# Narrow FFN chunks moved to plain float32 up-projection, with W1 packed beside W2 and b1

A Trainium2 kernel in raw Bass, reviewed for correctness before it was run.

## The reference

~~~python
import numpy as np
import jax
import jax.numpy as jnp
def _softmax(x, axis=-1):
    return jax.nn.softmax(x, axis=axis)
def _gelu(x):
    return jax.nn.gelu(x, approximate=True)
def _silu(x):
    return jax.nn.silu(x)
def _sigmoid(x):
    return jax.nn.sigmoid(x)
def _layernorm(x, axis=-1, eps=1e-05):
    m = jnp.mean(x, axis=axis, keepdims=True)
    v = jnp.var(x, axis=axis, keepdims=True)
    return (x - m) / jnp.sqrt(v + eps)
def _scatter_add(tgt, idx, src, axis=0):
    return tgt.at[idx].add(src)
def _segment_sum(src, seg, n):
    return jax.ops.segment_sum(src, seg, n)
kernel_name = 'mk_adj_ffn_d1_adj_r2_c822c0'
def setup_inputs(seed: int=0):
    np.random.seed(seed)
    _w = jnp.asarray
    def _rec_inputs():
        import jax
        import jax.numpy as jnp
        _gk = jax.random.key(seed)
        x = 7.22e-05 + 1 * jax.random.normal(jax.random.fold_in(_gk, 1), (128, 128, 128), jnp.float32)
        _a = jax.random.bernoulli(jax.random.fold_in(_gk, 2), 0.0625, (128, 128, 128))
        _a = jnp.logical_or(_a, jnp.swapaxes(_a, -1, -2))
        _a = jnp.logical_or(_a, jnp.eye(128, dtype=bool))
        _af = _a.astype(jnp.float32)
        _af = _af * jax.random.uniform(jax.random.fold_in(_gk, 3), (128, 128, 128), jnp.float32, 0.05, 1)
        adj = _af
        return (x, adj)
    x, adj = _rec_inputs()
    def _L0_gnn_setup():
        import jax, jax.numpy as jnp
        import numpy as np
        B, K, H = (32, 512, 128)
        LN_EPS = 1e-05
        def layer_norm(x, gamma, beta):
            mu = jnp.mean(x, axis=-1, keepdims=True)
            var = jnp.mean(jnp.square(x - mu), axis=-1, keepdims=True)
            return (x - mu) * jax.lax.rsqrt(var + LN_EPS) * gamma + beta
        key = jax.random.key(seed)
        k1, k2, k3, k4 = jax.random.split(key, 4)
        x = jax.random.normal(k1, (B, K, H), dtype=jnp.float32)
        adj = jax.random.uniform(k2, (B, K, K), dtype=jnp.float32)
        s = 1.0 / np.sqrt(H)
        W_rel = jax.random.normal(k3, (H, H), dtype=jnp.float32) * s
        b_rel = jnp.zeros((H,), dtype=jnp.float32)
        W_root = jax.random.normal(k4, (H, H), dtype=jnp.float32) * s
        ln_gamma = jnp.ones((H,), dtype=jnp.float32)
        ln_beta = jnp.zeros((H,), dtype=jnp.float32)
        return {'x': x, 'adj': adj, 'W_rel': W_rel, 'b_rel': b_rel, 'W_root': W_root, 'ln_gamma': ln_gamma, 'ln_beta': ln_beta}
    _L0_gnn_all = _L0_gnn_setup()
    _L0_gnn_in = {k: v for k, v in _L0_gnn_all.items() if k in ('W_rel', 'b_rel', 'W_root', 'ln_gamma', 'ln_beta')}
    del _L0_gnn_all
    def _L0_ffn_setup():
        import jax, jax.numpy as jnp
        import numpy as np
        B, S, D, E, H, K = (4, 2048, 128, 8, 256, 2)
        key = jax.random.key(seed)
        ks = jax.random.split(key, 6)
        x = jax.random.normal(ks[0], (B, S, D), jnp.float32)
        Wg = jax.random.normal(ks[1], (D, E), jnp.float32) * 0.02
        bg = jnp.zeros((E,), jnp.float32)
        W1 = jax.random.normal(ks[2], (E, D, H), jnp.float32) * 0.02
        b1 = jnp.zeros((E, H), jnp.float32)
        W2 = jax.random.normal(ks[3], (E, H, D), jnp.float32) * 0.02
        b2 = jnp.zeros((E, D), jnp.float32)
        return {'x': x, 'Wg': Wg, 'bg': bg, 'W1': W1, 'b1': b1, 'W2': W2, 'b2': b2}
    _L0_ffn_all = _L0_ffn_setup()
    _L0_ffn_in = {k: v for k, v in _L0_ffn_all.items() if k in ('Wg', 'bg', 'W1', 'b1', 'W2', 'b2')}
    del _L0_ffn_all
    return {'x': x, 'adj': adj, 'L0_gnn_W_rel': _L0_gnn_in['W_rel'], 'L0_gnn_b_rel': _L0_gnn_in['b_rel'], 'L0_gnn_W_root': _L0_gnn_in['W_root'], 'L0_gnn_ln_gamma': _L0_gnn_in['ln_gamma'], 'L0_gnn_ln_beta': _L0_gnn_in['ln_beta'], 'L0_ffn_Wg': _L0_ffn_in['Wg'], 'L0_ffn_bg': _L0_ffn_in['bg'], 'L0_ffn_W1': _L0_ffn_in['W1'], 'L0_ffn_b1': _L0_ffn_in['b1'], 'L0_ffn_W2': _L0_ffn_in['W2'], 'L0_ffn_b2': _L0_ffn_in['b2']}
def reference(x, adj, L0_gnn_W_rel, L0_gnn_b_rel, L0_gnn_W_root, L0_gnn_ln_gamma, L0_gnn_ln_beta, L0_ffn_Wg, L0_ffn_bg, L0_ffn_W1, L0_ffn_b1, L0_ffn_W2, L0_ffn_b2):
    import jax
    import jax.numpy as jnp
    def _L0_gnn_ref(x, adj, W_rel, b_rel, W_root, ln_gamma, ln_beta):
        import jax, jax.numpy as jnp
        import numpy as np
        B, K, H = (32, 512, 128)
        LN_EPS = 1e-05
        def layer_norm(x, gamma, beta):
            mu = jnp.mean(x, axis=-1, keepdims=True)
            var = jnp.mean(jnp.square(x - mu), axis=-1, keepdims=True)
            return (x - mu) * jax.lax.rsqrt(var + LN_EPS) * gamma + beta
        h = layer_norm(x, ln_gamma, ln_beta)
        agg = jnp.einsum('bij,bjh->bih', adj, h)
        conv = jnp.einsum('bkh,ho->bko', agg, W_rel) + b_rel + jnp.einsum('bkh,ho->bko', h, W_root)
        return x + jax.nn.relu(conv)
    def _L0_ffn_ref(x, Wg, bg, W1, b1, W2, b2):
        import jax, jax.numpy as jnp
        import numpy as np
        B, S, D, E, H, K = (4, 2048, 128, 8, 256, 2)
        Bv, Sv, Dv = x.shape
        gate_scores = x @ Wg + bg
        _, idx = jax.lax.top_k(gate_scores, K)
        mask = jax.nn.one_hot(idx, E, dtype=x.dtype).sum(axis=-2)
        xf = x.reshape(-1, Dv)
        mf = mask.reshape(-1, E)
        h = jax.nn.gelu(jnp.einsum('td,edh->teh', xf, W1) + b1[None], approximate=False)
        y = jnp.einsum('teh,ehd->ted', h, W2) + b2[None]
        out = jnp.einsum('ted,te->td', y, mf)
        return out.reshape(Bv, Sv, Dv)
    x = x + _L0_gnn_ref(_layernorm(x, axis=-1), adj, L0_gnn_W_rel, L0_gnn_b_rel, L0_gnn_W_root, L0_gnn_ln_gamma, L0_gnn_ln_beta)
    x = x + _L0_ffn_ref(_layernorm(x, axis=-1), L0_ffn_Wg, L0_ffn_bg, L0_ffn_W1, L0_ffn_b1, L0_ffn_W2, L0_ffn_b2)
    return x
_drawn_inputs = setup_inputs
def setup_inputs(seed=0):
    import zlib
    import numpy as np
    out = dict(_drawn_inputs(seed))
    spreads = {'L0_gnn_b_rel': (0.0, 0.299),
     'L0_gnn_ln_gamma': (1.0, 0.2),
     'L0_gnn_ln_beta': (0.0, 0.1),
     'L0_ffn_bg': (0.0, 0.1),
     'L0_ffn_b1': (0.0, 0.8),
     'L0_ffn_b2': (0.0, 0.1)}
    factors = {'L0_ffn_W1': 2.962}
    for name, (base, spread) in spreads.items():
        noise = np.random.default_rng([zlib.crc32(name.encode()), seed]).standard_normal(out[name].shape)
        drawn = base * np.exp(spread * noise) if base else spread * noise
        out[name] = jnp.asarray(drawn.astype(out[name].dtype))
    for name, factor in factors.items():
        out[name] = (out[name] * factor).astype(out[name].dtype)
    return out
~~~

## The kernel before

This version passed the check below.

Parts that the change does not touch are left out, as marked.

~~~python
from contextlib import ExitStack
import numpy as np
import concourse.bass as bass
from concourse import mybir
F32 = mybir.dt.float32
F32R = mybir.dt.float32r
BF16 = mybir.dt.bfloat16
U32 = mybir.dt.uint32
I32 = mybir.dt.int32
ALU = mybir.AluOpType
ACT = mybir.ActivationFunctionType
AX = mybir.AxisListType
P = 128
GRAPHS = 128
TOKENS = GRAPHS * P
UB = 4
UNITS = GRAPHS // UB
A_DEEP = 8
A_LOOPS = UNITS // A_DEEP
LOADS = 4
E = 8
HID = 256
HT = HID // P
EPS = 1e-5
PAIRS = [(a, b) for a in range(E) for b in range(a + 1, E)]
NG = len(PAIRS)
CJ = 2
C = CJ * P
REGION = C + TOKENS
HALVES = (TOKENS - NG) // P + NG
NARROW = NG + 1
WIDE = (HALVES - NARROW + 1) // 2
CHUNKS = WIDE + NARROW
BUFS = 4
C_DEEP = 3 * BUFS
C_LOOPS = NARROW // BUFS
LATE = C_DEEP * (C_LOOPS + 1) - CHUNKS
ROW = 132
ID, MEAN, VAR, RSTD = P, P + 1, P + 2, P + 3
PACK = HT * P + HT
BIG = 1e38
T_IDENT = 0
T_TRI = T_IDENT + P
T_W = T_TRI + P
T_CODE = T_W + E
T_BASE = T_CODE + NG
T_VALS = T_BASE + NG
T_PAIR = T_VALS + 5 * NG
T_SINGLE = T_PAIR + 1
T_SIZE = T_SINGLE + 1
T_ROW = T_SIZE + 1
T_COLS = T_ROW + CJ + 1
def tiles(k, q):
    return 1 if q % 3 == 1 and (not isinstance(k, int) or k > 0 or q >= C_DEEP - BUFS) else CJ
NARROW_CHUNKS = slice(C_DEEP - 2 - LATE, CHUNKS, 3)
def constants():
# ... lines 57 to 65 left out
    narrow = np.zeros(P, bool)
    narrow[NARROW_CHUNKS] = True
    assert narrow.sum() == NARROW == C_DEEP // 3 * C_LOOPS + 1 and 2 * WIDE + NARROW >= HALVES
    t[:, T_PAIR] = np.where(narrow, -1, np.cumsum(~narrow) - 1)
    t[:, T_SINGLE] = np.where(narrow, np.cumsum(narrow) - 1, -1)
    t[CHUNKS:, T_PAIR] = -1
    t[:, T_SIZE] = np.where(narrow, P, C)
    t[:, T_ROW:T_ROW + CJ] = CJ * np.arange(P)[:, None] + np.arange(CJ)
    t[:, T_ROW + CJ] = np.arange(P)
    ids = (np.arange(P)[:, None] + P * np.arange(GRAPHS)[None, :]).astype(np.uint32)
    pad = np.zeros((P, CJ * ROW), np.uint32)
    pad[:, ID::ROW] = TOKENS
    return t, ids, pad
def back(k, q, d, deep):
    return (k, q - d) if q >= d else (k - 1, q - d + deep)
def exists(k, q, d, deep, n):
    return not isinstance(k, int) or 0 <= deep * k + q - d < n
def unit(k, q, d=0):
    return exists(k, q, d, A_DEEP, UNITS)
def number(k, q):
    return C_DEEP * k + q - LATE
def chunk(k, q, d=0):
    return exists(k, q, LATE + d, C_DEEP, CHUNKS)
def scattered(k, q):
    if isinstance(k, int) and k == 0:
        return 16 * sum(tiles(0, i) for i in range(LATE + q % BUFS, q, BUFS))
    first = sum(tiles(0, i) for i in range(LATE + q % BUFS, C_DEEP, BUFS))
    body = sum(tiles(1, i) for i in range(0, C_DEEP, BUFS))
    return 16 * (first + body * (k - 1) + sum(tiles(1, i) for i in range(q % BUFS, q, BUFS)))
def build(nc, x, adj, W_rel, b_rel, W_root, gamma, beta, Wg, bg, W1, b1, W2, b2, table, ids, pad, out):
    rows_dram = nc.dram_tensor("rows_by_group", [NG * REGION, ROW], F32, kind="Internal").ap()
    with ExitStack() as ctx:
        def sb(name, shape, dt=F32):
            return ctx.enter_context(nc.sbuf_tensor(name, shape, dt))
        def sem(name):
            return ctx.enter_context(nc.semaphore(name))
        def sems(name, n):
            return [sem(f"{name}{i}") for i in range(n)]
        tab = sb("tab", [P, T_COLS])
        ident = tab[:, T_IDENT:T_IDENT + P]
        tok_ids = sb("tok_ids", [P, GRAPHS], U32)
        pad_rows = sb("pad_rows", [P, CJ * ROW], U32)
        tri = sb("tri", [P, P], BF16)
        tri_rest = sb("tri_rest", [P, P], BF16)
# ... lines 110 to 112 left out
        base_row = sb("base_row", [1, 2 * UB, NG])
        w_in = sb("w_in", [P, 2, P])
        w_gam = sb("w_gam", [P, 2, P])
        center = sb("center", [P, P])
        gam = sb("gam", [P, 1])
        bet = sb("bet", [P, 1])
        bet_mat = sb("bet_mat", [P, P])
        brel_b = sb("brel_b", [P, P])
        const_b = sb("const_b", [P, 2, P])
        part = sb("part", [P, 2, P])
        const_hml = sb("const_hml", [P, 3, 2, P], BF16)
        const_k = sb("const_k", [P, 2, P], BF16)
        wg_in = sb("wg_in", [P, E])
        wg = sb("wg", [P, E])
        bgb = sb("bgb", [P, E])
        w1_in = sb("w1_in", [P, E, HID])
        w1_hl = sb("w1_hl", [P, E, 2, HID], F32R)
        experts = sb("experts", [P, E, PACK])
        b2b = sb("b2b", [P, E, P])
        b2_pair = sb("b2_pair", [P, NG, P])
        xin = sb("xin", [P, LOADS, UB, P])
        ain = sb("ain", [P, LOADS, UB, P])
        st1 = sb("st1", [P, 2, UB, 6])
        mv1 = sb("mv1", [P, 2, UB, 2])
        var1 = sb("var1", [P, 2, 2, UB])
        std1 = sb("std1", [P, 2, 2, UB])
        rstd1 = sb("rstd1", [P, 4, 2, UB])
        xr_scale = sb("xr_scale", [P, 4, UB])
        bias = sb("bias", [P, 4, 2, UB])
        st2 = sb("st2", [P, 2, UB, 6])
        var2 = sb("var2", [P, 2, UB])
# ... lines 144 to 152 left out
        PB = 2 * UB
# ... lines 154 to 187 left out
        last_at = sb("last_at", [P, NG])
        near = sb("near", [P, NG])
        picked = sb("picked", [P, 5, NG])
        chunk_cols = sb("chunk_cols", [P, 5], I32)
        repeated = sb("repeated", [P, P])
        drop = sb("drop", [P, P, CJ])
        chunk_tab = sb("chunk_tab", [1, CHUNKS * 4], I32)
        rows = sb("rows", [P, BUFS, CJ, ROW])
        rows_u = rows[:, :, :, :].bitcast(U32)
        row_ids = sb("row_ids", [P, BUFS, CJ], U32)
        out_ids = sb("out_ids", [P, BUFS, CJ], U32)
        w1buf = sb("w1buf", [P, BUFS, 2, 2, HID], F32R)
        wbuf = sb("wbuf", [P, BUFS, 2, PACK])
        xs = sb("xs", [P, 2, CJ, P])
        xsT = sb("xsT", [P, 2, 2, C], F32R)
        xb = sb("xb", [P, BUFS, CJ, P])
        gT = sb("gT", [P, 2, 2, HT, C])
        ob = sb("ob", [P, BUFS, CJ, P])
        bank = [ctx.enter_context(nc.psum_tensor(f"bank{i}", [P, 512], F32)) for i in range(8)]
        def four(b):
            return b[:, :].rearrange("p (b c) -> p b c", b=UB)
        ps_a, ps_z, ps_x1, ps_p = four(bank[0]), four(bank[1]), four(bank[3]), four(bank[4])
        ps_c = [four(bank[2]), four(bank[5])]
        ps_g = bank[6][:, 0:PB * E].rearrange("p (b e) -> p b e", b=PB)
        ps_r = bank[7][:, 0:PB * NG].rearrange("p (b g) -> p b g", b=PB)
        ps_cb = bank[5][:, 0:2 * P].rearrange("p (w c) -> p w c", w=2)
        ps_wg = bank[6][:, 0:E]
        ps_xs = [bank[0][:, 0:C], bank[7][:, 0:C]]
        ps_h = [[bank[1 + 2 * t + s][:, :].rearrange("p (k c) -> p k c", k=HT) for s in range(2)] for t in range(2)]
        ps_y = [bank[5 + t][:, 0:C].rearrange("p (j c) -> p j c", j=CJ) for t in range(2)]
        s_tab = sem("tables_in")
        s_small = sem("small_weights_in")
        s_exp = sem("experts_in")
        s_pad = sem("padding_rows_out")
        s_ready = sem("constants_built")
# ... lines 223 to 225 left out
        s_ids_in = sem("token_ids_and_padding_rows_in")
        s_b2 = sem("b2_pairs_and_w1_parts_step")
        s_x = sems("x_in", LOADS)
        s_adj = sems("adj_in", LOADS)
# ... lines 230 to 266 left out
        s_rows = sems("rows_in", BUFS)
        s_w = sem("weights_copied")
        s_xs = sem("chunk_normed")
        s_xb = sem("rows_used")
        s_ids = sem("ids_taken")
        s_w2 = sem("second_weights_copied")
        s_psxs = sem("chunk_xT_in_psum")
        s_xsT = sem("chunk_xT_high_part_ready")
        s_xsL = sem("chunk_xT_low_part_ready")
        s_h = sem("hidden_in_psum")
        s_gel = sem("gelu_ready")
        s_y = sem("y_in_psum")
# ... lines 279 to 282 left out
        SMALL = 7
        EXPERT_LOADS = 2 + 2 * HT
        block = ctx.enter_context(nc.Block())
        @block.sync
        def _(sp):
            sp.dma_start(tab[:, :], table).then_inc(s_tab, 16)
            def load(k, q):
                m, n = q % LOADS, A_DEEP * k + q
                if unit(k, q, LOADS):
                    sp.wait_ge(s_xr, n + 1 - LOADS)
                    sp.wait_ge(s_xr_last, n + 1 - LOADS)
                    sp.wait_ge(s_psa, n + 1 - LOADS)
                sp.dma_start(xin[:, m], x[bass.ds(UB * A_DEEP * k + UB * q, UB)].rearrange("b p c -> p b c"))\
                    .then_inc(s_x[m], 16)
                sp.dma_start(ain[:, m], adj[bass.ds(UB * A_DEEP * k + UB * q, UB)].rearrange("b p c -> p b c"))\
                    .then_inc(s_adj[m], 16)
            for q in range(LOADS):
                load(0, q)
            sp.dma_start(b2b[:, :, :], b2[None, :, :].to_broadcast([P, E, P])).then_inc(s_exp, 16)
            sp.dma_start(w1_in[:, :, :], W1.rearrange("e d h -> d e h")).then_inc(s_exp, 16)
            for k in range(HT):
                sp.dma_start(experts[:, :, k * P:(k + 1) * P],
                             W2[:, k * P:(k + 1) * P, :].rearrange("e h d -> h e d")).then_inc(s_exp, 16)
                sp.dma_start(experts[:, :, HT * P + k], b1[:, k * P:(k + 1) * P].rearrange("e h -> h e"),
                             allow_slow_non_contiguous=True).then_inc(s_exp, 16)
            sp.dma_start(pad_rows[:, :], pad).then_inc(s_ids_in, 16)
            sp.dma_start(tok_ids[:, :], ids).then_inc(s_ids_in, 16)
            sp.wait_ge(s_ids_in, 32)
            padding = rows_dram.bitcast(U32).rearrange("(g r) c -> g r c", g=NG)[:, 0:C, :]\
                .rearrange("g (p j) c -> p g (j c)", j=CJ)
            some = NG // (A_DEEP - LOADS)
            for q in range(LOADS, A_DEEP):
                load(0, q)
                g = some * (q - LOADS)
                sp.dma_start(padding[:, g:g + some], pad_rows[:, None, :].to_broadcast([P, some, CJ * ROW]))\
                    .then_inc(s_pad, 16)
            with sp.Fori(1, A_LOOPS) as k:
                for q in range(A_DEEP):
                    load(k, q)
            sp.wait_ge(s_tbd, 1)
            sp.dma_start(chunk_tab[0:1, :].rearrange("o (c v) -> o c v", v=4), chunk_cols[0:CHUNKS, 0:4])\
                .then_inc(s_tbm, 16)
            sp.wait_ge(s_tbm, 16)
            sp.wait_ge(s_pad, 16 * (A_DEEP - LOADS))
            for q in range(A_DEEP):
                sp.wait_ge(s_scat[q], 16 * UB * A_LOOPS)
            def load_rows(k, q):
                n, m, size = number(k, q), q % BUFS, tiles(k, q) * P
                if chunk(k, q, BUFS):
                    sp.wait_ge(s_xb, n + 1 - BUFS)
                first = sp.value_load(chunk_tab[0:1, bass.ds(4 * n, 1)], min_val=0, max_val=NG * REGION - size)
                sp.dma_start(rows[:, m, 0:tiles(k, q)],
                             rows_dram[bass.ds(first, size)].rearrange("(p j) c -> p j c", j=tiles(k, q)))\
                    .then_inc(s_rows[m], 16)
            for q in range(LATE, C_DEEP):
                load_rows(0, q)
            with sp.Fori(1, C_LOOPS + 1) as k:
                for q in range(C_DEEP):
                    load_rows(k, q)
            for m in range(BUFS):
                sp.wait_ge(s_out[m], scattered(C_LOOPS + 1, m))
        @block.gpsimd
        def _(pool):
            pool.memset(ones[:, :], 1.0).then_inc(s_ready, 1)
            pool.memset(ones_row[:, :], 1.0).then_inc(s_ready, 1)
            pool.memset(ones_f[:, :], 1.0).then_inc(s_ready, 1)
            pool.memset(zero_g[:, :], 0.0).then_inc(s_ready, 1)
            pool.wait_ge(s_exp, 16 * EXPERT_LOADS)
            g = 0
            for a in range(E - 1):
                n = E - 1 - a
                pool.tensor_tensor(b2_pair[:, g:g + n], b2b[:, a:a + 1].to_broadcast([P, n, P]), b2b[:, a + 1:E],
                                   ALU.add)
                g += n
            pool.tensor_copy(w1_hl[:, :, 0], w1_in[:, :, :]).then_inc(s_b2, 1)
            pool.wait_ge(s_b2, 1)
            pool.tensor_tensor(w1_hl[:, :, 1], w1_in[:, :, :], w1_hl[:, :, 0].bitcast(F32), ALU.subtract)\
                .then_inc(s_b2, 1)
            pool.wait_ge(s_ids_in, 32)
            def scatter(k, q):
                n, pair = A_DEEP * k + q, A_DEEP // 2 * k + q // 2
                if unit(k, q, A_DEEP):
                    pool.wait_ge(s_scat[q], 16 * UB * k)
                pool.sem_inc(s_turn_pool, 1)
                pool.tensor_copy(row_u[:, q, :, ID], tok_ids[:, bass.ds(UB * A_DEEP * k + UB * q, UB)])\
                    .then_inc(s_rid, 1)
                pool.wait_ge(s_rid, n + 1)
                pool.wait_ge(s_pos, pair + 1)
                pool.sem_inc(s_turn_pool, 1)
                for b in range(UB):
                    g = UB * (q % 2) + b
                    pool.indirect_dma_start(rows_dram,
                                            bass.IndirectOffsetOnAxis(ap=pos[:, q // 2, g:g + 1], axis=0),
                                            row[:, q, b], None).then_inc(s_scat[q], 16)
            for q in range(A_DEEP):
                scatter(0, q)
            with pool.Fori(1, A_LOOPS) as k:
                for q in range(A_DEEP):
                    scatter(k, q)
            def scatter_out(k, q):
                m = q % BUFS
                pool.wait_ge(s_ob, number(k, q) + 1)
                pool.sem_inc(s_turn_pool, 1)
                for j in range(tiles(k, q)):
                    pool.indirect_dma_start(out, bass.IndirectOffsetOnAxis(ap=out_ids[:, m, j:j + 1], axis=0),
                                            ob[:, m, j], None, bounds_check=TOKENS - 1, oob_is_err=False)\
                        .then_inc(s_out[m], 16)
            for q in range(LATE, C_DEEP):
                scatter_out(0, q)
            with pool.Fori(1, C_LOOPS + 1) as k:
                for q in range(C_DEEP):
                    scatter_out(k, q)
        @block.scalar
        def _(act):
# ... lines 397 to 403 left out
            def adj_transposed(k, q):
                n, t = A_DEEP * k + q, q % 2
                act.wait_ge(s_psa, n + 1)
                if unit(k, q, 2):
                    act.wait_ge(s_conv, n - 1)
                act.activation(aT[:, t], ps_a, ACT.Copy).then_inc(s_aT, 1)
            def products_copied(k, q):
                n, t = A_DEEP * k + q, q % 2
                act.wait_ge(s_pspr, n + 1)
                if unit(k, q, 2):
                    act.wait_ge(s_conv, n - 1)
                act.activation(pr[:, t], ps_p, ACT.Copy).then_inc(s_pr, 1)
            def normed(k, q):
                n, t = A_DEEP * k + q, q % 2
# ... lines 418 to 420 left out
                for b in range(UB):
                    last = act.activation(z[:, t, b], xin[:, q % LOADS, b], ACT.Identity,
                                          bias=bias[:, q % 4, 1, b:b + 1], scale=rstd1[:, q % 4, 1, b:b + 1])
                last.then_inc(s_z, 1)
            def z_transposed(k, q):
                n, t = A_DEEP * k + q, q % 2
                act.wait_ge(s_psz, n + 1)
                if unit(k, q, 2):
                    act.wait_ge(s_conv, n - 1)
                act.activation(zT[:, t], ps_z, ACT.Copy).then_inc(s_zT, 1)
            def x1_transposed(k, q):
                n, t = A_DEEP * k + q, q % 2
                act.wait_ge(s_psx1, n + 1)
                if unit(k, q, 2):
                    act.wait_ge(s_gate, n - 1)
                act.activation(x1T[:, t], ps_x1, ACT.Copy).then_inc(s_x1T, 1)
            def residual(k, q):
                n, t = A_DEEP * k + q, q % 2
                if unit(k, q, 2):
                    act.wait_ge(s_x1, n - 1)
                for b in range(UB - 1):
                    last = act.activation(xr[:, t, b], xin[:, q % LOADS, b], ACT.Identity,
                                          bias=bias[:, q % 4, 0, b:b + 1], scale=xr_scale[:, q % 4, b:b + 1])
                last.then_inc(s_xr, 1)
            def stds1(k, q):
# ... lines 446 to 463 left out
                    if unit(k, q, 1):
                        z_transposed(*back(k, q, 1, A_DEEP))
                    if unit(k, q):
                        stds1(k, q)
                    if unit(k, q, 2):
                        residual(*back(k, q, 2, A_DEEP))
            slots(0)
            with act.Fori(1, A_LOOPS) as k:
                slots(k)
            slots(A_LOOPS)
            def second_weights(k, q):
                n, m = number(k, q), q % BUFS
                if chunk(k, q, BUFS):
                    act.wait_ge(s_y, n + 1 - BUFS)
                e = act.value_load(chunk_tab[0:1, bass.ds(4 * n + 2, 1)], min_val=0, max_val=E - 1)
                act.activation(w1buf[:, m, 1], w1_hl[:, bass.ds(e, 1)].rearrange("p o w c -> p (o w) c"), ACT.Copy)
                act.activation(wbuf[:, m, 1], experts[:, bass.ds(e, 1)].rearrange("p o c -> p (o c)"), ACT.Copy)\
                    .then_inc(s_w2, 1)
            def chunk_xT(k, q):
                n, t, size = number(k, q), q % 2, tiles(k, q) * P
                act.wait_ge(s_psxs, n + 1)
                if chunk(k, q, 2):
                    act.wait_ge(s_h, n - 1)
                act.activation(xsT[:, t, 0, 0:size], ps_xs[t][:, 0:size], ACT.Copy).then_inc(s_xsT, 1)
            def gelus(k, q):
                n, t, m, size = number(k, q), q % 2, q % BUFS, tiles(k, q) * P
                act.wait_ge(s_w, n + 1)
                act.wait_ge(s_h, n + 1)
                if chunk(k, q, 2):
                    act.wait_ge(s_y, n - 1)
                for s in range(2):
                    for h in range(HT):
                        last = act.activation(gT[:, t, s, h, 0:size], ps_h[t][s][:, h, 0:size], ACT.Gelu,
                                              bias=wbuf[:, m, s, HT * P + h:HT * P + h + 1])
                last.then_inc(s_gel, 1)
            def chunk_slots(k):
                for q in range(C_DEEP):
                    if chunk(k, q):
                        second_weights(k, q)
                        chunk_xT(k, q)
                    if chunk(k, q, 1):
                        gelus(*back(k, q, 1, C_DEEP))
            act.activation(gelu_warm[:, :], zero_g[:, 0:1], ACT.Gelu)
            act.wait_ge(s_tbm, 16)
            act.wait_ge(s_exp, 16 * EXPERT_LOADS)
            act.wait_ge(s_b2, 2)
            chunk_slots(0)
            with act.Fori(1, C_LOOPS + 1) as k:
                chunk_slots(k)
            chunk_slots(C_LOOPS + 1)
        @block.vector
        def _(dve):
            dve.wait_ge(s_tab, 16)
            dve.wait_ge(s_ready, 4)
            dve.tensor_copy(tri[:, :], tab[:, T_TRI:T_TRI + P]).then_inc(s_setup, 1)
# ... lines 519 to 527 left out
            def fold_constants():
# ... lines 529 to 534 left out
                dve.wait_ge(s_const, 4)
                dve.tensor_tensor(part[:, :, :], const_b[:, :, :], const_hml[:, 0], ALU.subtract).then_inc(s_const, 1)
                dve.wait_ge(s_const, 5)
                dve.tensor_copy(const_hml[:, 1], part[:, :, :]).then_inc(s_const, 1)
                dve.wait_ge(s_const, 6)
                dve.tensor_tensor(part[:, :, :], part[:, :, :], const_hml[:, 1], ALU.subtract).then_inc(s_const, 1)
                dve.wait_ge(s_const, 7)
                dve.tensor_copy(const_hml[:, 2], part[:, :, :]).then_inc(s_const, 1)
# ... lines 543 to 587 left out
            def last_residual(k, q):
                m, b = q % 4, UB - 1
                dve.wait_ge(s_coef, A_DEEP * k + q + 1)
                dve.tensor_scalar(xr[:, q % 2, b], xin[:, q % LOADS, b], xr_scale[:, m, b:b + 1],
                                  bias[:, m, 0, b:b + 1], ALU.mult, ALU.add).then_inc(s_xr_last, 1)
            def stats2(k, q, b):
                if b == 0:
# ... lines 595 to 611 left out
            TOP_STEPS = 12
# ... lines 613 to 733 left out
            STEPS = 0
# ... lines 735 to 743 left out
            dve.wait_ge(s_cnt, UNITS // 2)
            step(dve.tensor_tensor(cnt[:, :], ps_r[:, 0], base, ALU.subtract))
            step(dve.tensor_scalar(cnt_up[:, :], cnt[:, :], float(P - 1), None, ALU.add))
            dve.tensor_scalar(halves_i[:, 0], cnt_up[:, :], C.bit_length() - 1, None, ALU.logical_shift_right)
# ... lines 748 to 752 left out
            step(last)
            dve.tensor_tensor(c_beg[:, :, :], c_end[:, :, :], halves[:, :, :], ALU.subtract)
            step(dve.tensor_scalar(over[:, :], narrow_no, c_end[:, 1, NG - 1:NG], None, ALU.subtract))
            dve.tensor_scalar(is_over[:, :], over[:, :], 0.0, None, ALU.is_ge)
            step(dve.tensor_scalar(over_i[:, :], over[:, :], 0.0, None, ALU.max))
# ... lines 758 to 765 left out
            for w, no in ((0, pair_no[:, :]), (1, narrow_no)):
                dve.tensor_scalar(in_beg[:, w], c_beg[:, w], no, None, ALU.is_le)
                dve.tensor_scalar(in_end[:, w], c_end[:, w], no, None, ALU.is_gt)
            dve.tensor_scalar(at_both[:, 0], c_beg[:, 0], pair_at[:, :], -float(C), ALU.subtract, ALU.mult)
            dve.tensor_scalar(at_both[:, 1], halves[:, 0], float(C), None, ALU.mult)
            step(dve.tensor_scalar(last_at[:, :], cnt[:, :], tab[:, T_SIZE:T_SIZE + 1], None, ALU.subtract))
            step(dve.tensor_tensor(in_both[:, :, :], in_beg[:, :, :], in_end[:, :, :], ALU.mult))
            dve.tensor_tensor(in_g[:, :], in_both[:, 0], in_both[:, 1], ALU.add)
            step(dve.tensor_tensor(at_both[:, :, :], at_both[:, :, :], in_both[:, :, :], ALU.mult))
            step(dve.tensor_tensor(at[:, :], at_both[:, 0], at_both[:, 1], ALU.add))
            step(dve.tensor_tensor(near[:, :], at[:, :], last_at[:, :], ALU.min))
            dve.tensor_tensor(vals[:, 4], at[:, :], near[:, :], ALU.subtract)
            step(dve.tensor_tensor(vals[:, 0], near[:, :], base, ALU.add))
            step(dve.tensor_tensor(picked[:, :, :], vals, in_g[:, None, :].to_broadcast([P, 5, NG]), ALU.mult))
# ... lines 780 to 783 left out
            dve.wait_ge(s_repb, 1)
            dve.tensor_tensor(drop[:, :, :], tab[:, None, T_ROW:T_ROW + CJ].to_broadcast([P, P, CJ]),
                              bank[0][:, 0:P, None].to_broadcast([P, P, CJ]), ALU.is_lt).then_inc(s_rep, 1)
            dve.wait_ge(s_rep, 2)
            dve.tensor_tensor(drop[:, NARROW_CHUNKS, 0],
                              tab[:, T_ROW + CJ:T_ROW + CJ + 1].to_broadcast([P, NARROW]),
                              bank[0][:, NARROW_CHUNKS], ALU.is_lt).then_inc(s_rep, 1)
            dve.wait_ge(s_rep, 3)
            dve.tensor_scalar(drop[:, :, :], drop[:, :, :], float(TOKENS), None, ALU.mult).then_inc(s_rep, 1)
            dve.wait_ge(s_rep, 4)
            dve.wait_ge(s_tbm, 16)
            dve.wait_ge(s_b2, 2)
            def value(n, v, top):
                return dve.value_load(chunk_tab[0:1, bass.ds(4 * n + v, 1)], min_val=0, max_val=top)
            def prepare(k, q, e, g):
                n, t, m, nt = number(k, q), q % 2, q % BUFS, tiles(k, q)
                if chunk(k, q, BUFS):
                    dve.wait_ge(s_y, n + 1 - BUFS)
                dve.tensor_copy(w1buf[:, m, 0], w1_hl[:, bass.ds(e, 1)].rearrange("p o w c -> p (o w) c"))
                dve.tensor_copy(wbuf[:, m, 0], experts[:, bass.ds(e, 1)].rearrange("p o c -> p (o c)"))\
                    .then_inc(s_w, 1)
                dve.wait_ge(s_rows[m], 16 * (C_DEEP // BUFS * k + q // BUFS + 1 - LATE // BUFS))
                if chunk(k, q, 2):
                    dve.wait_ge(s_psxs, n - 1)
                for j in range(nt):
                    last = dve.tensor_scalar(xs[:, t, j], rows[:, m, j, 0:P], rows[:, m, j, MEAN:MEAN + 1],
                                             rows[:, m, j, RSTD:RSTD + 1], ALU.subtract, ALU.mult)
                last.then_inc(s_xs, 1)
                if chunk(k, q, BUFS):
                    dve.wait_ge(s_ob, n + 1 - BUFS)
                dve.tensor_tensor(row_ids[:, m, 0:nt], rows_u[:, m, 0:nt, ID],
                                  drop[:, bass.ds(n, 1), 0:nt].rearrange("p o j -> p (o j)"), ALU.add)\
                    .then_inc(s_ids, 1)
                dve.tensor_tensor(xb[:, m, 0:nt], rows[:, m, 0:nt, 0:P],
                                  b2_pair[:, bass.ds(g, 1)].to_broadcast([P, nt, P]), ALU.add).then_inc(s_xb, 1)
            def low_part(k, q):
                n, t, size = number(k, q), q % 2, tiles(k, q) * P
                dve.wait_ge(s_xsT, n + 1)
                dve.tensor_tensor(xsT[:, t, 1, 0:size], ps_xs[t][:, 0:size], xsT[:, t, 0, 0:size].bitcast(F32),
                                  ALU.subtract).then_inc(s_xsL, 1)
            def finish(k, q):
                n, t, m, nt = number(k, q), q % 2, q % BUFS, tiles(k, q)
                dve.wait_ge(s_y, n + 1)
                if chunk(k, q, BUFS):
                    dve.wait_ge(s_out[m], scattered(k, q))
                dve.wait_ge(s_ids, n + 1)
                dve.tensor_copy(out_ids[:, m, 0:nt], row_ids[:, m, 0:nt])
                dve.wait_ge(s_xb, n + 1)
                dve.tensor_tensor(ob[:, m, 0:nt], ps_y[t][:, 0:nt], xb[:, m, 0:nt], ALU.add).then_inc(s_ob, 1)
            def chunk_slots(k):
                for q in range(C_DEEP):
                    if chunk(k, q):
                        e, g = value(number(k, q), 1, E - 1), value(number(k, q), 3, NG - 1)
                    if chunk(k, q, 4):
                        finish(*back(k, q, 4, C_DEEP))
                    if chunk(k, q):
                        prepare(k, q, e, g)
                    if chunk(k, q, 1):
                        low_part(*back(k, q, 1, C_DEEP))
            chunk_slots(0)
            with dve.Fori(1, C_LOOPS + 1) as k:
# ... lines 845 to 847 left out
        def _(pe):
# ... lines 849 to 864 left out
            def products(k, q):
# ... lines 866 to 869 left out
                else:
                    pe.wait_ge(s_const, 11)
                pe.matmul(ps_p, ones[:, :], const_k[:, 0, None, :].to_broadcast([P, UB, P]), start=True, stop=False,
                          skip_group_check=True)
                for b in range(UB):
                    last = pe.matmul(ps_p[:, b], zT[:, t, b], w_gam[:, 0], start=False, stop=b == UB - 1,
                                     skip_group_check=True)
                last.then_inc(s_pspr, 1)
            def conv(k, q):
                n, t = A_DEEP * k + q, q % 2
                if unit(k, q, 2):
                    pe.wait_ge(s_x1, n - 1)
                pe.matmul(ps_c[t], ones[:, :], const_k[:, 1, None, :].to_broadcast([P, UB, P]), start=True, stop=False,
                          skip_group_check=True)
                pe.wait_ge(s_zT, n + 1)
# ... lines 885 to 901 left out
            def gates(k, q):
# ... lines 903 to 906 left out
                for b in range(UB):
                    last = pe.matmul(ps_g[:, UB * t + b], x1T[:, t, b], wg[:, :], start=True, stop=True)
                last.then_inc(s_gate, 1)
            def ranks(pair):
                pe.wait_ge(s_hot, pair + 1)
                last = pe.matmul(ps_r, tri[:, :], onehot[:, :, :], start=False, stop=False, skip_group_check=True)
                for b in range(PB - 1):
                    m = PB - 1 - b
                    last = pe.matmul(ps_r[:, b + 1:PB], ones[:, :], onehot[:, b:b + 1].to_broadcast([P, m, NG]),
                                     start=False, stop=False, skip_group_check=True)
                last.then_inc(s_rank, 1)
            def counts(pair):
                pe.wait_ge(s_rread, pair + 1)
                pe.matmul(ps_r, tri_rest[:, :], onehot[:, :, :], start=False, stop=False, skip_group_check=True)
                for b in range(1, PB):
                    last = pe.matmul(ps_r[:, 0:b], ones[:, :], onehot[:, b:b + 1].to_broadcast([P, b, NG]),
                                     start=False, stop=False, skip_group_check=True)
                last.then_inc(s_cnt, 1)
            def slots(k):
                for q in range(A_DEEP):
# ... lines 927 to 929 left out
                    if unit(k, q, 3):
                        x1_transposes(*back(k, q, 3, A_DEEP))
                    if q % 2 == 0 and unit(k, q, 6):
                        ranks(pair)
                    if unit(k, q, 1):
                        z_transposes(*back(k, q, 1, A_DEEP))
                    if q % 2 == 1 and unit(k, q, 7):
                        counts(pair)
                    if unit(k, q, 3):
# ... lines 939 to 945 left out
            pe.wait_ge(s_setup, 6)
            pe.matmul(ps_r, ones_row[:, :], base_row[:, :, :], start=True, stop=False, skip_group_check=True)
            pe.matmul(ps_cb, bet_mat[:, :], w_in[:, :, :], start=True, stop=True)
            pe.matmul(ps_wg, center[:, :], wg_in[:, :], start=True, stop=True).then_inc(s_fold, 1)
            slots(0)
            with pe.Fori(1, A_LOOPS) as k:
                slots(k)
            slots(A_LOOPS)
            pe.wait_ge(s_rep, 1)
            pe.matmul(bank[0][:, 0:P], ones_f[:, :], repeated[:, :], start=True, stop=True).then_inc(s_repb, 1)
            def chunk_transpose(k, q):
                n, t, nt = number(k, q), q % 2, tiles(k, q)
                pe.wait_ge(s_xs, n + 1)
                if chunk(k, q, 2):
                    pe.wait_ge(s_xsL, n - 1)
                for j in range(nt):
                    last = pe.transpose(ps_xs[t][:, j * P:(j + 1) * P], xs[:, t, j], ident)
                last.then_inc(s_psxs, 1)
            def up(k, q):
                n, t, m, size = number(k, q), q % 2, q % BUFS, tiles(k, q) * P
                pe.wait_ge(s_w, n + 1)
                pe.wait_ge(s_w2, n + 1)
                pe.wait_ge(s_xsL, n + 1)
                if chunk(k, q, 2):
                    pe.wait_ge(s_gel, n - 1)
                for s in range(2):
                    for h in range(HT):
                        for w, v in ((0, 0), (0, 1), (1, 0)):
                            last = pe.matmul(ps_h[t][s][:, h, 0:size], w1buf[:, m, s, w, h * P:(h + 1) * P],
                                             xsT[:, t, v, 0:size], start=w + v == 0, stop=w == 1)
                last.then_inc(s_h, 1)
            def down(k, q):
                n, t, m, nt = number(k, q), q % 2, q % BUFS, tiles(k, q)
                pe.wait_ge(s_gel, n + 1)
                if chunk(k, q, 2):
                    pe.wait_ge(s_ob, n - 1)
                for j in range(nt):
                    for s in range(2):
                        for h in range(HT):
                            last = pe.matmul(ps_y[t][:, j], gT[:, t, s, h, j * P:(j + 1) * P],
                                             wbuf[:, m, s, h * P:(h + 1) * P],
                                             start=s + h == 0, stop=s + h == HT)
                last.then_inc(s_y, 1)
            def chunk_slots(k):
                for q in range(C_DEEP):
                    if chunk(k, q):
                        chunk_transpose(k, q)
                    if chunk(k, q, 1):
                        up(*back(k, q, 1, C_DEEP))
                    if chunk(k, q, 2):
                        down(*back(k, q, 2, C_DEEP))
            chunk_slots(0)
            with pe.Fori(1, C_LOOPS + 1) as k:
                chunk_slots(k)
            chunk_slots(C_LOOPS + 1)
INPUTS = ["x", "adj", "L0_gnn_W_rel", "L0_gnn_b_rel", "L0_gnn_W_root", "L0_gnn_ln_gamma", "L0_gnn_ln_beta",
          "L0_ffn_Wg", "L0_ffn_bg", "L0_ffn_W1", "L0_ffn_b1", "L0_ffn_W2", "L0_ffn_b2"]
def kernel(**inputs):
# ... lines 1004 to 1011 left out
    for name, a in named:
        arrays[f"in_{name}"] = a
        args.append(nc.dram_tensor(f"in_{name}", a.shape, _mybir.dt.from_np(a.dtype), kind="ExternalInput").ap())
    out = nc.dram_tensor("out_rows", (TOKENS, P), _mybir.dt.float32, kind="ExternalOutput").ap()
    build(nc, *args, out)
    r = _run(nc, [arrays], core_ids=[0])
    return r.results[0]["out_rows"].reshape(GRAPHS, P, P)
~~~

## The change

One-tile chunks no longer need the split of W1 and x into high and low float32r parts. They run one float32 matmul per hidden half on W1 itself, which now sits in `experts` and travels in `wbuf`. Two-tile chunks keep the three-term float32r product and skip the W1 columns when weights are copied. This removes the ScalarE copy of x for narrow chunks and the `w1buf` copies on both ScalarE and VectorE.

~~~diff
--- before.py
+++ after.py
@@ -32,13 +32,14 @@
 WIDE = (HALVES - NARROW + 1) // 2
 CHUNKS = WIDE + NARROW
 BUFS = 4
 C_DEEP = 3 * BUFS
+LEFT_OUT = {CJ: HID, 1: 0}
 C_LOOPS = NARROW // BUFS
 LATE = C_DEEP * (C_LOOPS + 1) - CHUNKS
 ROW = 132
 ID, MEAN, VAR, RSTD = P, P + 1, P + 2, P + 3
-PACK = HT * P + HT
+PACK = HID + HT * P + HT
 BIG = 1e38
 T_IDENT = 0
 T_TRI = T_IDENT + P
 T_W = T_TRI + P
@@ -85,8 +86,13 @@
 def number(k, q):
     return C_DEEP * k + q - LATE
 def chunk(k, q, d=0):
     return exists(k, q, LATE + d, C_DEEP, CHUNKS)
+def wide_chunks(k, q):
+    if isinstance(k, int) and k == 0:
+        return sum(tiles(0, i) == CJ for i in range(LATE, q + 1))
+    body = sum(tiles(1, i) == CJ for i in range(C_DEEP))
+    return wide_chunks(0, C_DEEP - 1) + body * (k - 1) + sum(tiles(1, i) == CJ for i in range(q + 1))
 def scattered(k, q):
     if isinstance(k, int) and k == 0:
         return 16 * sum(tiles(0, i) for i in range(LATE + q % BUFS, q, BUFS))
     first = sum(tiles(0, i) for i in range(LATE + q % BUFS, C_DEEP, BUFS))
@@ -124,9 +130,8 @@
         const_k = sb("const_k", [P, 2, P], BF16)
         wg_in = sb("wg_in", [P, E])
         wg = sb("wg", [P, E])
         bgb = sb("bgb", [P, E])
-        w1_in = sb("w1_in", [P, E, HID])
         w1_hl = sb("w1_hl", [P, E, 2, HID], F32R)
         experts = sb("experts", [P, E, PACK])
         b2b = sb("b2b", [P, E, P])
         b2_pair = sb("b2_pair", [P, NG, P])
@@ -199,8 +204,9 @@
         w1buf = sb("w1buf", [P, BUFS, 2, 2, HID], F32R)
         wbuf = sb("wbuf", [P, BUFS, 2, PACK])
         xs = sb("xs", [P, 2, CJ, P])
         xsT = sb("xsT", [P, 2, 2, C], F32R)
+        xsT_narrow = sb("xsT_narrow", [P, P])
         xb = sb("xb", [P, BUFS, CJ, P])
         gT = sb("gT", [P, 2, 2, HT, C])
         ob = sb("ob", [P, BUFS, CJ, P])
         bank = [ctx.enter_context(nc.psum_tensor(f"bank{i}", [P, 512], F32)) for i in range(8)]
@@ -298,13 +304,13 @@
                     .then_inc(s_adj[m], 16)
             for q in range(LOADS):
                 load(0, q)
             sp.dma_start(b2b[:, :, :], b2[None, :, :].to_broadcast([P, E, P])).then_inc(s_exp, 16)
-            sp.dma_start(w1_in[:, :, :], W1.rearrange("e d h -> d e h")).then_inc(s_exp, 16)
+            sp.dma_start(experts[:, :, 0:HID], W1.rearrange("e d h -> d e h")).then_inc(s_exp, 16)
             for k in range(HT):
-                sp.dma_start(experts[:, :, k * P:(k + 1) * P],
+                sp.dma_start(experts[:, :, HID + k * P:HID + (k + 1) * P],
                              W2[:, k * P:(k + 1) * P, :].rearrange("e h d -> h e d")).then_inc(s_exp, 16)
-                sp.dma_start(experts[:, :, HT * P + k], b1[:, k * P:(k + 1) * P].rearrange("e h -> h e"),
+                sp.dma_start(experts[:, :, HID + HT * P + k], b1[:, k * P:(k + 1) * P].rearrange("e h -> h e"),
                              allow_slow_non_contiguous=True).then_inc(s_exp, 16)
             sp.dma_start(pad_rows[:, :], pad).then_inc(s_ids_in, 16)
             sp.dma_start(tok_ids[:, :], ids).then_inc(s_ids_in, 16)
             sp.wait_ge(s_ids_in, 32)
@@ -353,11 +359,11 @@
                 n = E - 1 - a
                 pool.tensor_tensor(b2_pair[:, g:g + n], b2b[:, a:a + 1].to_broadcast([P, n, P]), b2b[:, a + 1:E],
                                    ALU.add)
                 g += n
-            pool.tensor_copy(w1_hl[:, :, 0], w1_in[:, :, :]).then_inc(s_b2, 1)
+            pool.tensor_copy(w1_hl[:, :, 0], experts[:, :, 0:HID]).then_inc(s_b2, 1)
             pool.wait_ge(s_b2, 1)
-            pool.tensor_tensor(w1_hl[:, :, 1], w1_in[:, :, :], w1_hl[:, :, 0].bitcast(F32), ALU.subtract)\
+            pool.tensor_tensor(w1_hl[:, :, 1], experts[:, :, 0:HID], w1_hl[:, :, 0].bitcast(F32), ALU.subtract)\
                 .then_inc(s_b2, 1)
             pool.wait_ge(s_ids_in, 32)
             def scatter(k, q):
                 n, pair = A_DEEP * k + q, A_DEEP // 2 * k + q // 2
@@ -475,17 +481,20 @@
                 n, m = number(k, q), q % BUFS
                 if chunk(k, q, BUFS):
                     act.wait_ge(s_y, n + 1 - BUFS)
                 e = act.value_load(chunk_tab[0:1, bass.ds(4 * n + 2, 1)], min_val=0, max_val=E - 1)
-                act.activation(w1buf[:, m, 1], w1_hl[:, bass.ds(e, 1)].rearrange("p o w c -> p (o w) c"), ACT.Copy)
-                act.activation(wbuf[:, m, 1], experts[:, bass.ds(e, 1)].rearrange("p o c -> p (o c)"), ACT.Copy)\
+                skip = LEFT_OUT[tiles(k, q)]
+                if skip:
+                    act.activation(w1buf[:, m, 1], w1_hl[:, bass.ds(e, 1)].rearrange("p o w c -> p (o w) c"), ACT.Copy)
+                act.activation(wbuf[:, m, 1, skip:PACK],
+                               experts[:, bass.ds(e, 1), skip:PACK].rearrange("p o c -> p (o c)"), ACT.Copy)\
                     .then_inc(s_w2, 1)
             def chunk_xT(k, q):
-                n, t, size = number(k, q), q % 2, tiles(k, q) * P
+                n, t = number(k, q), q % 2
                 act.wait_ge(s_psxs, n + 1)
                 if chunk(k, q, 2):
                     act.wait_ge(s_h, n - 1)
-                act.activation(xsT[:, t, 0, 0:size], ps_xs[t][:, 0:size], ACT.Copy).then_inc(s_xsT, 1)
+                act.activation(xsT[:, t, 0], ps_xs[t], ACT.Copy).then_inc(s_xsT, 1)
             def gelus(k, q):
                 n, t, m, size = number(k, q), q % 2, q % BUFS, tiles(k, q) * P
                 act.wait_ge(s_w, n + 1)
                 act.wait_ge(s_h, n + 1)
@@ -493,14 +502,15 @@
                     act.wait_ge(s_y, n - 1)
                 for s in range(2):
                     for h in range(HT):
                         last = act.activation(gT[:, t, s, h, 0:size], ps_h[t][s][:, h, 0:size], ACT.Gelu,
-                                              bias=wbuf[:, m, s, HT * P + h:HT * P + h + 1])
+                                              bias=wbuf[:, m, s, PACK - HT + h:PACK - HT + h + 1])
                 last.then_inc(s_gel, 1)
             def chunk_slots(k):
                 for q in range(C_DEEP):
                     if chunk(k, q):
                         second_weights(k, q)
+                    if chunk(k, q) and tiles(k, q) == CJ:
                         chunk_xT(k, q)
                     if chunk(k, q, 1):
                         gelus(*back(k, q, 1, C_DEEP))
             act.activation(gelu_warm[:, :], zero_g[:, 0:1], ACT.Gelu)
@@ -798,11 +808,13 @@
             def prepare(k, q, e, g):
                 n, t, m, nt = number(k, q), q % 2, q % BUFS, tiles(k, q)
                 if chunk(k, q, BUFS):
                     dve.wait_ge(s_y, n + 1 - BUFS)
-                dve.tensor_copy(w1buf[:, m, 0], w1_hl[:, bass.ds(e, 1)].rearrange("p o w c -> p (o w) c"))
-                dve.tensor_copy(wbuf[:, m, 0], experts[:, bass.ds(e, 1)].rearrange("p o c -> p (o c)"))\
-                    .then_inc(s_w, 1)
+                skip = LEFT_OUT[nt]
+                if skip:
+                    dve.tensor_copy(w1buf[:, m, 0], w1_hl[:, bass.ds(e, 1)].rearrange("p o w c -> p (o w) c"))
+                dve.tensor_copy(wbuf[:, m, 0, skip:PACK],
+                                experts[:, bass.ds(e, 1), skip:PACK].rearrange("p o c -> p (o c)")).then_inc(s_w, 1)
                 dve.wait_ge(s_rows[m], 16 * (C_DEEP // BUFS * k + q // BUFS + 1 - LATE // BUFS))
                 if chunk(k, q, 2):
                     dve.wait_ge(s_psxs, n - 1)
                 for j in range(nt):
@@ -816,12 +828,18 @@
                     .then_inc(s_ids, 1)
                 dve.tensor_tensor(xb[:, m, 0:nt], rows[:, m, 0:nt, 0:P],
                                   b2_pair[:, bass.ds(g, 1)].to_broadcast([P, nt, P]), ALU.add).then_inc(s_xb, 1)
             def low_part(k, q):
-                n, t, size = number(k, q), q % 2, tiles(k, q) * P
-                dve.wait_ge(s_xsT, n + 1)
-                dve.tensor_tensor(xsT[:, t, 1, 0:size], ps_xs[t][:, 0:size], xsT[:, t, 0, 0:size].bitcast(F32),
-                                  ALU.subtract).then_inc(s_xsL, 1)
+                n, t = number(k, q), q % 2
+                if tiles(k, q) < CJ:
+                    dve.wait_ge(s_psxs, n + 1)
+                    if chunk(k, q, 3):
+                        dve.wait_ge(s_h, n - 2)
+                    dve.tensor_copy(xsT_narrow[:, :], ps_xs[t][:, 0:P]).then_inc(s_xsL, 1)
+                    return
+                dve.wait_ge(s_xsT, wide_chunks(k, q))
+                dve.tensor_tensor(xsT[:, t, 1], ps_xs[t], xsT[:, t, 0].bitcast(F32), ALU.subtract)\
+                    .then_inc(s_xsL, 1)
             def finish(k, q):
                 n, t, m, nt = number(k, q), q % 2, q % BUFS, tiles(k, q)
                 dve.wait_ge(s_y, n + 1)
                 if chunk(k, q, BUFS):
@@ -961,19 +979,23 @@
                 for j in range(nt):
                     last = pe.transpose(ps_xs[t][:, j * P:(j + 1) * P], xs[:, t, j], ident)
                 last.then_inc(s_psxs, 1)
             def up(k, q):
-                n, t, m, size = number(k, q), q % 2, q % BUFS, tiles(k, q) * P
+                n, t, m = number(k, q), q % 2, q % BUFS
                 pe.wait_ge(s_w, n + 1)
                 pe.wait_ge(s_w2, n + 1)
                 pe.wait_ge(s_xsL, n + 1)
                 if chunk(k, q, 2):
                     pe.wait_ge(s_gel, n - 1)
                 for s in range(2):
                     for h in range(HT):
+                        if tiles(k, q) < CJ:
+                            last = pe.matmul(ps_h[t][s][:, h, 0:P], wbuf[:, m, s, h * P:(h + 1) * P],
+                                             xsT_narrow[:, :], start=True, stop=True)
+                            continue
                         for w, v in ((0, 0), (0, 1), (1, 0)):
-                            last = pe.matmul(ps_h[t][s][:, h, 0:size], w1buf[:, m, s, w, h * P:(h + 1) * P],
-                                             xsT[:, t, v, 0:size], start=w + v == 0, stop=w == 1)
+                            last = pe.matmul(ps_h[t][s][:, h], w1buf[:, m, s, w, h * P:(h + 1) * P],
+                                             xsT[:, t, v], start=w + v == 0, stop=w == 1)
                 last.then_inc(s_h, 1)
             def down(k, q):
                 n, t, m, nt = number(k, q), q % 2, q % BUFS, tiles(k, q)
                 pe.wait_ge(s_gel, n + 1)
@@ -982,9 +1004,9 @@
                 for j in range(nt):
                     for s in range(2):
                         for h in range(HT):
                             last = pe.matmul(ps_y[t][:, j], gT[:, t, s, h, j * P:(j + 1) * P],
-                                             wbuf[:, m, s, h * P:(h + 1) * P],
+                                             wbuf[:, m, s, HID + h * P:HID + (h + 1) * P],
                                              start=s + h == 0, stop=s + h == HT)
                 last.then_inc(s_y, 1)
             def chunk_slots(k):
                 for q in range(C_DEEP):
~~~

## The check

The check is the build for the chip, then a run in the instruction-level simulator with its race detector on. The run must end, and the outputs must be finite and agree with the reference within bounds. The ways it can end:

A. it passes
B. a data race: two accesses to the same memory (SBUF, PSUM or DRAM) that nothing orders, a PSUM bank conflict among them
C. a semaphore race: a wait that different increments can meet, or an increment or clear that is not ordered with a wait and can change what the wait sees
D. deadlock or hang: instructions wait on each other for ever, whether the build finds the cycle, the simulator stops, or the run times out
E. NaN or inf turns up in an output or on the way
F. wrong values: finite, but they differ from the reference by more than the check allows
G. a read of memory that was never written or still holds another tile's data, or an access out of bounds
H. the build refuses the kernel: no space, an operand or instruction that the hardware rules do not allow, or a check of the builder such as low-precision accumulation
I. the chip stops the program with an error

## The review, before the run

Sizes: NG=28, HALVES=155, NARROW=29, WIDE=63, CHUNKS=92, C_DEEP=12, C_LOOPS=7, LATE=4. Narrow chunks are q=10 in trip 0 and q=1, 4, 7, 10 in trips 1 to 7. Their numbers are 6, 9, ..., 90, always three apart.

**`s_xsT` counts.** ScalarE now increments it only for wide chunks, and `low_part` waits on `wide_chunks(k, q)`.
- `wide_chunks(0, 11)` is 7 and the body adds 8 per trip.
- Chunk 8 (k=1, q=0) gives 8, and chunks 0..8 hold one narrow, so 8 is right. Chunk 20 (k=2, q=0) gives 16, and 21−5=16.
- Across the back edge, `(k-1, 11)` at k=1 gives 7−8+8=7, right for chunk 7. The final call `(7, 11)` gives 63=WIDE.
- The symbolic form matches that of `scattered`, which already builds. No other wait on `s_xsT` is shown.

**`s_xsL`, `s_h`, `s_w`, `s_w2`.** Each still rises once per chunk in both branches, so every `n + 1` wait keeps its meaning.

**`xsT_narrow` (one buffer).** VectorE writes it and PE `up` reads it after `pe.wait_ge(s_xsL, n + 1)`. The previous reader is `up(n-3)`, covered by `dve.wait_ge(s_h, n - 2)`. The first use, n=6, waits for 4. PE issues `up(n-3)` before `chunk_transpose(n)`, so this wait adds no cycle.

**`xsT`.** ScalarE waits `s_h >= n-1`, so `up(n-2)` and all earlier `up` calls are done, also when n−2 was narrow. VectorE inherits that order through `s_xsT`.

**`ps_xs` in banks 0 and 7.** A narrow chunk is read by VectorE only, after `s_psxs`. `chunk_transpose(n+2)` waits `s_xsL >= n+1`. For a wide chunk ScalarE reads, then VectorE reads after `s_xsT`. No two engines meet in the bank. A narrow read covers only the 128 columns that were transposed.

**`wbuf` and `w1buf`.** Both writers wait `s_y >= n-3`. `down(n-4)` follows `up(n-4)` on PE and follows `gelus(n-4)` through `s_gel`, so all readers of the slot are finished. A wide chunk leaves W1 columns 0:256 of `wbuf` stale or unwritten and never reads them. A narrow chunk does not read `w1buf`.

**Layout.** PACK=514: W1 at 0:256, W2 at 256:512, b1 at 512:514. The loads, the bias `PACK - HT + h`, `down` and the narrow `up` all agree. W1 has d on partitions, as lhsT needs. `s_exp` still receives six loads, equal to EXPERT_LOADS, before GpSimd reads `experts`.

**PSUM groups.** Each narrow matmul has start and stop set. The second half's start clears bits of the same bank but not data, as the Trainium skill's "PSUM — Partial Sum Buffer" states, and the first half is already complete. Float32 operands are the same kind `down` uses.

**Trip boundaries.** `back` crosses a loop edge only into q>=8, where `tiles` agrees for k=0 and symbolic k. Narrow `low_part` and `up` run one slot later at q<=11, in the same trip. All start-up chunks 0 to 5 are wide, so the hand-over from the first phase is unchanged.

**Numerics.** Narrow chunks become plain float32 and wide ones keep their arithmetic.

**SBUF space.** `experts` gains the 8 KiB that `w1_in` gave up; `wbuf` grows by 8 KiB and `xsT_narrow` adds 0.5 KiB. Visible tensors plus a guess for hidden ones come to roughly 193 KiB per partition. The Trainium skill's "SBUF — State Buffer" puts about 208 KiB as usable.

**Least trusted place.** `experts[:, bass.ds(e, 1), skip:PACK].rearrange("p o c -> p (o c)")` merges a size-1 dim of step 514 with 258 columns. The existing `drop[:, bass.ds(n, 1), 0:nt].rearrange("p o j -> p (o j)")` with nt=1 also merges dims whose steps do not chain, and it built. That, with the space estimate, leaves a small chance of a refusal.

Chances: A 89, B 2, C 1, D 1, E 0.5, F 1.5, G 1, H 3.5, I 0.5.

Forecast: A

## The result

The version passed the check.

## An earlier try

An earlier version of this change failed with a semaphore race:

~~~text
SemaphoreRace: Activation (I-1861) increments semaphore 172:chunk_xT_high_part_ready from 6 to 7 and is not ordered after DVE (I-4053)'s wait for it >= 6, which can be met by Activation (I-1836) (incremented it to 6) and also by this update: on hardware the wait may pass after either.
~~~

From that version to this one:

~~~diff
--- before.py
+++ after.py
@@ -81,18 +81,23 @@
     return (k, q - d) if q >= d else (k - 1, q - d + deep)
 def exists(k, q, d, deep, n):
     return not isinstance(k, int) or 0 <= deep * k + q - d < n
 def unit(k, q, d=0):
     return exists(k, q, d, A_DEEP, UNITS)
 def number(k, q):
     return C_DEEP * k + q - LATE
 def chunk(k, q, d=0):
     return exists(k, q, LATE + d, C_DEEP, CHUNKS)
+def wide_chunks(k, q):
+    if isinstance(k, int) and k == 0:
+        return sum(tiles(0, i) == CJ for i in range(LATE, q + 1))
+    body = sum(tiles(1, i) == CJ for i in range(C_DEEP))
+    return wide_chunks(0, C_DEEP - 1) + body * (k - 1) + sum(tiles(1, i) == CJ for i in range(q + 1))
 def scattered(k, q):
     if isinstance(k, int) and k == 0:
         return 16 * sum(tiles(0, i) for i in range(LATE + q % BUFS, q, BUFS))
     first = sum(tiles(0, i) for i in range(LATE + q % BUFS, C_DEEP, BUFS))
     body = sum(tiles(1, i) for i in range(0, C_DEEP, BUFS))
     return 16 * (first + body * (k - 1) + sum(tiles(1, i) for i in range(q % BUFS, q, BUFS)))
 def build(nc, x, adj, W_rel, b_rel, W_root, gamma, beta, Wg, bg, W1, b1, W2, b2, table, ids, pad, out):
     rows_dram = nc.dram_tensor("rows_by_group", [NG * REGION, ROW], F32, kind="Internal").ap()
     with ExitStack() as ctx:
@@ -479,21 +484,18 @@
                 e = act.value_load(chunk_tab[0:1, bass.ds(4 * n + 2, 1)], min_val=0, max_val=E - 1)
                 skip = LEFT_OUT[tiles(k, q)]
                 if skip:
                     act.activation(w1buf[:, m, 1], w1_hl[:, bass.ds(e, 1)].rearrange("p o w c -> p (o w) c"), ACT.Copy)
                 act.activation(wbuf[:, m, 1, skip:PACK],
                                experts[:, bass.ds(e, 1), skip:PACK].rearrange("p o c -> p (o c)"), ACT.Copy)\
                     .then_inc(s_w2, 1)
             def chunk_xT(k, q):
                 n, t = number(k, q), q % 2
-                if tiles(k, q) < CJ:
-                    act.sem_inc(s_xsT, 1)
-                    return
                 act.wait_ge(s_psxs, n + 1)
                 if chunk(k, q, 2):
                     act.wait_ge(s_h, n - 1)
                 act.activation(xsT[:, t, 0], ps_xs[t], ACT.Copy).then_inc(s_xsT, 1)
             def gelus(k, q):
                 n, t, m, size = number(k, q), q % 2, q % BUFS, tiles(k, q) * P
                 act.wait_ge(s_w, n + 1)
                 act.wait_ge(s_h, n + 1)
                 if chunk(k, q, 2):
@@ -501,18 +503,19 @@
                 for s in range(2):
                     for h in range(HT):
                         last = act.activation(gT[:, t, s, h, 0:size], ps_h[t][s][:, h, 0:size], ACT.Gelu,
                                               bias=wbuf[:, m, s, PACK - HT + h:PACK - HT + h + 1])
                 last.then_inc(s_gel, 1)
             def chunk_slots(k):
                 for q in range(C_DEEP):
                     if chunk(k, q):
                         second_weights(k, q)
+                    if chunk(k, q) and tiles(k, q) == CJ:
                         chunk_xT(k, q)
                     if chunk(k, q, 1):
                         gelus(*back(k, q, 1, C_DEEP))
             act.activation(gelu_warm[:, :], zero_g[:, 0:1], ACT.Gelu)
             act.wait_ge(s_tbm, 16)
             act.wait_ge(s_exp, 16 * EXPERT_LOADS)
             act.wait_ge(s_b2, 2)
             chunk_slots(0)
             with act.Fori(1, C_LOOPS + 1) as k:
@@ -827,19 +830,19 @@
                                   b2_pair[:, bass.ds(g, 1)].to_broadcast([P, nt, P]), ALU.add).then_inc(s_xb, 1)
             def low_part(k, q):
                 n, t = number(k, q), q % 2
                 if tiles(k, q) < CJ:
                     dve.wait_ge(s_psxs, n + 1)
                     if chunk(k, q, 3):
                         dve.wait_ge(s_h, n - 2)
                     dve.tensor_copy(xsT_narrow[:, :], ps_xs[t][:, 0:P]).then_inc(s_xsL, 1)
                     return
-                dve.wait_ge(s_xsT, n + 1)
+                dve.wait_ge(s_xsT, wide_chunks(k, q))
                 dve.tensor_tensor(xsT[:, t, 1], ps_xs[t], xsT[:, t, 0].bitcast(F32), ALU.subtract)\
                     .then_inc(s_xsL, 1)
             def finish(k, q):
                 n, t, m, nt = number(k, q), q % 2, q % BUFS, tiles(k, q)
                 dve.wait_ge(s_y, n + 1)
                 if chunk(k, q, BUFS):
                     dve.wait_ge(s_out[m], scattered(k, q))
                 dve.wait_ge(s_ids, n + 1)
                 dve.tensor_copy(out_ids[:, m, 0:nt], row_ids[:, m, 0:nt])
~~~

## Which parts matter

Each of these was run through the same check:

- the change without its part at lines 503 to 823 (from `chunk_xT(k, q)`) of the kernel before: read memory that it had not written, or went out of bounds ("RuntimeError: Attempt to read data for sbuf tensor xsT_narrow (id: 100) accessed memory that's uninitialized")
- the change without its part at lines 965 to 986 (from `n, t, m, size = number(k, q), q % 2, q % BUFS, tiles(k, q) * P`) of the kernel before: read memory that it had not written, or went out of bounds ("RuntimeError: Attempt to read data for sbuf tensor wbuf (id: 97) accessed memory that's uninitialized")

## Why

The change takes narrow chunks off the ScalarE copy, so the riskiest place is `s_xsT`, which used to rise once per chunk. Now `if chunk(k, q) and tiles(k, q) == CJ:` lets only wide chunks raise it, and VectorE waits with `dve.wait_ge(s_xsT, wide_chunks(k, q))`. The counts agree: chunks 0 to 5 are wide, chunk 6 (trip 0, q=10) is narrow, and chunk 7 is the seventh wide one and waits for 7. Each later trip adds 8, and the last total is 63 = `WIDE`.

The earlier try decides what matters here. It kept `n + 1` and gave narrow chunks a bare `act.sem_inc(s_xsT, 1)`. There every chunk raised the semaphore once, so 5 to 6 was chunk 5's copy and 6 to 7 was chunk 6's bare increment. Nothing tied that increment to the end of chunk 5's copy. If it landed first, `low_part` of chunk 5 could pass its wait for 6 while ScalarE was still writing `xsT[:, t, 0]`. The Trainium skill's "PSUM — Partial Sum Buffer" explains the class: an increment on a sequencer-only instruction waits only until earlier engine instructions are dispatched.

Now every increment of `s_xsT` sits on the copy it reports, and narrow chunks synchronise on `s_psxs` instead. In the version before, adjacent chunks likewise raised the semaphore from successive ScalarE copies, and that version passed.

Dropping the bare increment but keeping `n + 1` would be another slip (not run). Chunk 8 is the eighth wide chunk and would wait for 9. The ninth increment belongs to chunk 10. Its copy needs `prepare` of chunk 10, which VectorE's code places after `low_part` of chunk 8. VectorE would therefore wait on work queued behind itself.

`xsT_narrow` is a single buffer. VectorE writes it after `dve.wait_ge(s_h, n - 2)`, so `up` of chunk n-3 is done, and narrow numbers are three apart (6, 9, 12, ...). PE reads it after `pe.wait_ge(s_xsL, n + 1)`. Without the part at lines 503 to 823, the old `low_part` still raised `s_xsL` but never filled the buffer, and the run stopped on uninitialised `xsT_narrow`. The semaphore count alone would not have exposed that.

The new layout needs its writers and readers to move together. `PACK` is 514, with W1 at 0:256, W2 at 256:512 and b1 at 512:514. A wide chunk copies only `skip:PACK`. Without the part at lines 965 to 986, `down` read `h * P` again. Those are W1 columns, which the wide chunks that first fill all four slots never write, and the run stopped on uninitialised `wbuf`.

The evidence leaves some things open. No run isolates the `s_h` guard on `xsT_narrow` or the `s_y` guards on `wbuf`. No run shows whether an increment attached to an engine instruction, but without the copy's waits, would satisfy the race detector. The build's success settles the SBUF space and the merged `rearrange`, but not the margin left.

## On a chip

The pass does not show that a chip's float32 matmul on narrow chunks rounds as the simulator's does, nor that the change is faster; nothing shown measures either. The order of the copies and waits rests on the code and on a race detector that rejected the earlier try.

## The review in hindsight

The forecast was right. The step that decided it was counting wide chunks against the waits: "`wide_chunks(0, 11)` is 7 and the body adds 8 per trip", checked across the back edge and to the final 63. The layout and `xsT_narrow` checks also name the dependences that the two runs with a part left out confirm.

There is one real flaw. The `s_xsT` paragraph checks the counts, the symbolic form and that no other wait is shown. It never asks which instruction carries each increment, or whether a later increment could satisfy an earlier wait. The earlier try had matching totals and still raced on exactly this semaphore. The line `act.activation(xsT[:, t, 0], ps_xs[t], ACT.Copy).then_inc(s_xsT, 1)` would have answered the first question; for the second, the version before had the same form and passed. The review placed its least trust in the `rearrange`, which built.

## What to carry to other kernels

When some trips skip a step, its semaphore can be counted over only the trips that perform it; do not fill the gap with a bare increment that nothing ties to the end of the engine's earlier copies. Matching totals are not enough: check that each increment sits on the engine instruction whose completion it reports, on a later compute instruction of the same engine, or behind a wait or an explicit drain that covers it, and check separately whether any other increment can satisfy the wait early. When fields move inside a packed buffer and some trips copy only part of it, follow every reader's offset to a writer on the same kind of trip.
